# A change to a kernel

A Trainium2 kernel in raw Bass. Each change is traced through the code before it is run; then its result is given, and at the end why.

## The inputs

The reference program's inputs, by name, type and shape:

~~~text
x: float32 [8, 128, 512]
ctx_4096: float32 [8, 128, 512]
mask_1x1xSxS2_bk0: bool [1, 1, 128, 128]
mask_Bx1x4096_ff1: float32 [8, 1, 512]
g_xattn: float32 [2]
g_ffn: float32 [2]
L0_xattn_Wq: float32 [512, 4096]
L0_xattn_Wk: float32 [512, 1024]
L0_xattn_Wv: float32 [512, 1024]
L0_xattn_Wo: float32 [4096, 512]
L0_ffn_W_base: float32 [512, 512]
L0_ffn_b_base: float32 [512]
L0_ffn_lora_A: float32 [16, 8, 512]
L0_ffn_lora_B: float32 [16, 512, 8]
L0_ffn_router_W: float32 [16, 512]
L0_ffn_router_b: float32 [16]
L0_ffn_domain_prior: float32 [16]
L0_ffn_active: int32 [4]
L1_xattn_Wq: float32 [64, 128]
L1_xattn_bq: float32 [64]
L1_xattn_Wk: float32 [64, 128]
L1_xattn_bk: float32 [64]
L1_xattn_Wv: float32 [64, 128]
L1_xattn_bv: float32 [64]
L1_xattn_Wo: float32 [128, 64]
L1_xattn_bo: float32 [128]
L1_ffn_W_gate: float32 [512, 8]
L1_ffn_b_gate: float32 [8]
L1_ffn_W_e: float32 [8, 512, 512]
L1_ffn_b_e: float32 [8, 512]
~~~

## The kernel

This version passes the check below. Parts that the changes do not touch are left out, as marked.

~~~python
from contextlib import ExitStack
import concourse.bass as bass
from concourse import mybir
F32 = mybir.dt.float32
F32R = mybir.dt.float32r
U8 = mybir.dt.uint8
I32 = mybir.dt.int32
ALU = mybir.AluOpType
ACT = mybir.ActivationFunctionType
AX = mybir.AxisListType
P = 128
B = 8
D = 512
# ... lines 14 to 23 left out
H1, DH = 8, 8
E1 = H1 * DH
VA = DH + 1
PATCH = D // P
EX = 8
CREDIT = 4
INV_SQRT_DH = float(1.0 / DH**0.5)
def flamingo_gated_two_layers(nc, x, ctx, ctx_t, mask_tq, mask_b, g_xattn, g_ffn, wq0, wk0, wv0, wo0,
# ... lines 32 to 34 left out
    with ExitStack() as stack:
        def sem(name):
            return stack.enter_context(nc.semaphore(name))
# ... lines 38 to 41 left out
        def sb(name, shape, dt=F32):
            size = 4
            for n in shape[1:]:
                size *= n
            if dt is U8:
                size //= 4
            at = place[0]
# ... lines 49 to 57 stand in the diff
        at_xt = place[0]
        xt_hi = sb("xt_hi", [P, KT, N], F32R)
        xt_lo = sb("xt_lo", [P, KT, N], F32R)
        h = sb("h", [P, 2, D])
# ... lines 62 to 91 left out
        wk1 = sb("wk1", [P, 2, P])
        wv1 = sb("wv1", [P, E1])
        wo1 = sb("wo1", [E1, P])
        bq1 = sb("bq1", [P, 2])
# ... lines 96 to 102 stand in the diff
        bo1g = sb("bo1g", [P, 1])
        wg = sb("wg", [P, KT, EX])
        wg_hi = sb("wg_hi", [P, KT, EX], F32R)
        wg_lo = sb("wg_lo", [P, KT, EX], F32R)
# ... lines 107 to 112 left out
        wq_raw = over("wq_raw", [P, KT, D])
        wq_lo = sb("wq_lo", [P, KT, D], F32R)
        wk_hi = sb("wk_hi", [P, KT, P], F32R)
        wk_raw = over("wk_raw", [P, KT, P])
        wk_lo = sb("wk_lo", [P, KT, P], F32R)
        wv_hi = sb("wv_hi", [P, KT, 2 * P], F32R)
        wv_raw = over("wv_raw", [P, KT, 2 * P])
# ... lines 120 to 155 left out
        lg_inv = sb("lg_inv", [P, 2])
        alpha = sb("alpha", [P, 2, ET])
        assert place[0] <= at_2
        place[0] = at_1
# ... lines 160 to 176 stand in the diff
        v_aug = sb("v_aug", [P, 2, PATCH, H1, VA])
# ... lines 178 to 184 stand in the diff
        rank_b = sb("rank_b", [P, B, EX, EX])
# ... lines 186 to 192 stand in the diff
        wq_in, wk_in, wv_in, wo_in = sem("wq_in"), sem("wk_in"), sem("wv_in"), sem("wo_in")
        ones_ok, prep_v, prep_a, prep_mm = sem("ones_ok"), sem("prep_v"), sem("prep_a"), sem("prep_mm")
        cap_ok, gates_ok = sem("cap_ok"), sem("gates_ok")
        stat_ok, aggr_ok, eps_ok, rstd_ok = sem("stat_ok"), sem("aggr_ok"), sem("eps_ok"), sem("rstd_ok")
        h_ok, ht_mm, hth_ok, htl_ok = sem("h_ok"), sem("ht_mm"), sem("hth_ok"), sem("htl_ok")
        cth_ok, ctl_ok = sem("cth_ok"), sem("ctl_ok")
        wkh_ok, wkl_ok, wvh_ok, wvl_ok = sem("wkh_ok"), sem("wkl_ok"), sem("wvh_ok"), sem("wvl_ok")
        wqh_ok, wql_ok, wo_hi_ok, wo_lo_ok = sem("wqh_ok"), sem("wql_ok"), sem("wo_hi_ok"), sem("wo_lo_ok")
        kp_mm, vp_mm, qp_mm, rot_ok, rope_ok, v_ok = sem("kp_mm"), sem("vp_mm"), sem("qp_mm"), sem("rot_ok"), sem("rope_ok"), sem("v_ok")
        s_mm, th_ok, ex_ok, e_ok = sem("s_mm"), sem("th_ok"), sem("ex_ok"), sem("e_ok")
        pv_mm, rec_ok, at_ok, at_mm = sem("pv_mm"), sem("rec_ok"), sem("at_ok"), sem("at_mm")
        ah_ok, al_ok, wo_mm, x1_ok = sem("ah_ok"), sem("al_ok"), sem("wo_mm"), sem("x1_ok")
        wb_in, ar_in, lb_in = sem("wb_in"), sem("ar_in"), sem("lb_in")
        wbh_ok, wbl_ok, bbg_ok = sem("wbh_ok"), sem("wbl_ok"), sem("bbg_ok")
        z_mm, lg_ok, lgm_ok, lge_ok = sem("z_mm"), sem("lg_ok"), sem("lgm_ok"), sem("lge_ok")
        lgs_ok, lgi_ok, al2_ok, zw_ok = sem("lgs_ok"), sem("lgi_ok"), sem("al2_ok"), sem("zw_ok")
        zt_mm, zt_ok, yb_mm, y_mm, tb_ok, x2_ok = sem("zt_mm"), sem("zt_ok"), sem("yb_mm"), sem("y_mm"), sem("tb_ok"), sem("x2_ok")
# ... lines 210 to 216 stand in the diff
        gelu_ok, c2_mm, tc_ok, x3_ok = sem("gelu_ok"), sem("c2_mm"), sem("tc_ok"), sem("x3_ok")
        we_in = [sem("we_in0"), sem("we_in1")]
        be_in = [sem("be_in0"), sem("be_in1")]
        weh_ok, wel_ok, gate_mm, sel_ok, rank_ok = sem("weh_ok"), sem("wel_ok"), sem("gate_mm"), sem("sel_ok"), sem("rank_ok")
        y2_mm, td_ok, r_ok, x4_ok, out_done = sem("y2_mm"), sem("td_ok"), sem("r_ok"), sem("x4_ok"), sem("out_done")
# ... lines 222 to 224 left out
        HALF = N // 2
        def heads(t):
            return t.rearrange("p (a c) -> p a c", a=4)
        def bcast(t, n):
            return t.unsqueeze(1).to_broadcast([t.shape[0], n, t.shape[-1]])
# ... lines 230 to 234 left out
        def _(sp):
# ... lines 236 to 281 left out
            for b in range(2, B):
                sp.wait_ge(pq_mm, CREDIT + 5 * (b - 1))
                load_ctx(b, b % 2)
            for e in range(2, EX):
                sp.wait_ge(wel_ok, CREDIT + 4 * (e - 1))
                sp.wait_ge(td_ok, CREDIT + B * (e - 1))
                load_expert(e, e % 2)
            for b in range(B):
                sp.wait_ge(x4_ok, CREDIT + B * (EX - 1) + 1 + b)
                sp.dma_start(out[b], X[:, b, :]).then_inc(out_done, 16)
            sp.wait_ge(out_done, 16 * B)
# ... lines 293 to 299 stand in the diff
            nc.gpsimd.memset(v_ones[:, :, :, :], 1.0).then_inc(ones_ok, 1)
            def row_scale(n, b, j):
                gp.wait_ge(aggr_ok, CREDIT + B * n + b + 1)
                nc.gpsimd.tensor_tensor(var_eps[:, j:j + 1], mean_var[:, j, 1:2], ln_eps[:, :], ALU.add).then_inc(eps_ok, 1)
                nc.gpsimd.tensor_copy(mean[:, bass.ds(b, 1)], mean_var[:, j, 0:1])
                gp.wait_ge(eps_ok, CREDIT + B * n + b + 1)
                nc.gpsimd.tensor_tensor(rstd[:, bass.ds(b, 1)], var_eps[:, j:j + 1], minus_half[:, 0:1], ALU.pow).then_inc(rstd_ok, 1)
            def lo_part(dst, raw, hi, done):
                nc.gpsimd.tensor_tensor(dst, raw, hi.bitcast(F32), ALU.subtract).then_inc(done, 1)
            def wk_split(g):
                gp.wait_ge(wkh_ok, CREDIT + g + 1)
                lo_part(wk_lo[:, :, :], wk_raw[:, :, :], wk_hi[:, :, :], wkl_ok)
            def wv_split(p):
                gp.wait_ge(wvh_ok, CREDIT + p + 1)
                lo_part(wv_lo[:, :, :], wv_raw[:, :, :], wv_hi[:, :, :], wvl_ok)
            def wq_split(g, k):
                gp.wait_ge(wqh_ok, CREDIT + KT * g + k + 1)
                lo_part(wq_lo[:, k, :], wq_raw[:, k, :], wq_hi[:, k, :], wql_ok)
            def wo_split(g, k):
                gp.wait_ge(wo_hi_ok, CREDIT + G * g + k + 1)
                lo_part(wo_lo[:, k, :], wo_raw[:, k, :], wo_hi[:, k, :], wo_lo_ok)
            def rope_sum(g, r):
                gp.wait_ge(rot_ok, CREDIT + 10 * g + r + 1)
                if r < 2:
                    dst = k_t[:, r * HALF:(r + 1) * HALF]
                else:
                    half, head = divmod(r - 2, G)
                    dst = q_t[:, head, half * HALF:(half + 1) * HALF]
                nc.gpsimd.tensor_tensor(dst, rot_a[:, r % 2, :], rot_b[:, r % 2, :], ALU.add).then_inc(rope_ok, 1)
            def group(g, p, odd, last=False):
# ... lines 330 to 333 left out
                if last:
                    for b in range(B):
                        row_scale(1, b, b % 2)
                        if b < KT:
                            gp.wait_ge(wbh_ok, CREDIT + b + 1)
                            lo_part(wb_lo[:, b, :], wb_raw[:, b, :], wb_hi[:, b, :], wbl_ok)
                        if b == KT:
                            gp.wait_ge(wbh_ok, CREDIT + KT + 1)
# ... lines 342 to 356 left out
                if b >= KT:
                    wq_split(0, b - KT)
            with gp.Fori(0, PAIRS - 1) as p:
                group(2 * p, p, False)
# ... lines 361 to 367 stand in the diff
                gp.wait_ge(tb_ok, CREDIT + b + 1)
                nc.gpsimd.tensor_tensor(X[:, b, :], X[:, b, :], t_b[:, j, :], ALU.add).then_inc(x2_ok, 1)
            mixed(0, 0)
            with gp.Fori(0, (B - 2) // 2) as i:
                mixed(2 * i + 1, 1)
                row_scale(2, 2 * i, 0)
                mixed(2 * i + 2, 0)
                row_scale(2, 2 * i + 1, 1)
            mixed(B - 1, 1)
# ... lines 377 to 390 stand in the diff
                for j in range(2):
                    keys(2 * i + j, j)
            def expert_lo(e, j, k):
                gp.wait_ge(weh_ok, CREDIT + 4 * e + k + 1)
                lo_part(we_lo[j][:, k, :], we_raw[:, j, k, :], we_hi[j][:, k, :], wel_ok)
            def attended(b, j):
                gp.wait_ge(tc_ok, CREDIT + b + 1)
                nc.gpsimd.tensor_tensor(X[:, b, :], X[:, b, :], t_c[:, j, :], ALU.add).then_inc(x3_ok, 1)
# ... lines 399 to 401 left out
            with gp.Fori(0, (B - 2) // 2) as i:
# ... lines 403 to 409 left out
            with gp.Fori(0, EX // 2 - 1) as i:
# ... lines 411 to 417 left out
        def _(ac):
            small = [
# ... lines 420 to 422 left out
                (iota[:, :], c_iota), (aug[:, :], c_aug), (lower[:, :, :], c_lower),
# ... lines 424 to 429 left out
                (bg[:, :], bgate.unsqueeze(0).to_broadcast([P, EX])),
            ]
            assert len(small) == N_SMALL
# ... lines 433 to 439 stand in the diff
                ac.wait_ge(wk_in, 16 * g + 16)
                hi_part(wk_hi[:, :, :], wk_raw[:, :, :], wkh_ok)
            def wv_split(p):
# ... lines 443 to 453 left out
            def values(p, t):
                ac.wait_ge(vp_mm, CREDIT + 4 * p + t + 1)
                nc.scalar.activation(v_ones[:, 2 * t:2 * t + 2, :, 0:P], ps[:, t % 2, :].rearrange("p (b s n) -> p b s n", b=2, s=2),
                                     ACT.Copy, scale=tanh_g[:, 0:1]).then_inc(v_ok, 1)
# ... lines 458 to 472 left out
            for b in range(B):
                ac.wait_ge(ht_mm, CREDIT + b + 1)
                nc.scalar.activation(xt_hi[:, :, b * P:(b + 1) * P], heads(ps[:, 4 + b % 2, :]), ACT.Copy).then_inc(hth_ok, 1)
                if b >= 3 and b < 3 + KT:
                    wq_split(0, b - 3)
            def group(g, p, odd, last=False, first=False):
                for k in range(G):
                    wo_split(g, k)
                if not odd and not first:
                    for t in range(4):
                        values(p, t)
                def weights(b):
                    bank = ps[:, 2 + b % 2, :]
                    ac.wait_ge(s_mm, CREDIT + B * g + b + 1)
                    nc.scalar.activation(bank, bank, ACT.Tanh, scale=LOGIT_SCALE / CAP).then_inc(th_ok, 1)
                    ac.wait_ge(th_ok, CREDIT + B * g + b + 1)
                    nc.scalar.activation(bank, bank, ACT.Exp, scale=CAP).then_inc(ex_ok, 1)
                weights(0)
                weights(1)
                for b in range(B):
# ... lines 493 to 496 left out
                    nc.scalar.activation(at_hi[:, b % 2, :], ps[:, 6, :], ACT.Copy).then_inc(ah_ok, 1)
# ... lines 498 to 505 left out
                    elif b == 0:
                        wk_split(g + 1)
                    elif b < 1 + KT:
                        wq_split(g + 1, b - 1)
                    elif b == 1 + KT and odd:
                        wv_split(p + 1)
            group(0, 0, False, first=True)
            group(1, 0, True)
            with ac.Fori(1, PAIRS - 1) as p:
# ... lines 515 to 518 left out
            def row_hi(b, j):
                ac.wait_ge(ht_mm, CREDIT + B + b + 1)
                ac.wait_ge(yb_mm, CREDIT + b - 1)
                nc.scalar.activation(ht_hi[:, j, :], ps[:, j, :], ACT.Copy).then_inc(hth_ok, 1)
            def mix(b, j, more):
# ... lines 524 to 526 left out
                nc.scalar.activation(lg_e[:, j, :], lg[:, j, :], ACT.Exp, bias=lg_max[:, j:j + 1]).then_inc(lge_ok, 1)
                ac.wait_ge(zt_mm, CREDIT + b + 1)
                nc.scalar.activation(z_wt[:, j, :], ps[:, 6, 0:P], ACT.Copy).then_inc(zt_ok, 1)
            ac.wait_ge(ht_mm, CREDIT + B + 1)
            nc.scalar.activation(ht_hi[:, 0, :], ps[:, 0, :], ACT.Copy).then_inc(hth_ok, 1)
            with ac.Fori(0, B // 2 - 1) as i:
                for j in range(2):
# ... lines 534 to 546 stand in the diff
                nc.scalar.activation(p_t[:, u % 2, :], ps[:, 4 + u % 2, :], ACT.Copy).then_inc(pt_ok, 1)
            def out_turned(b, j):
                ac.wait_ge(ot_mm, CREDIT + b + 1)
                nc.scalar.activation(o_t[:, b, :], ps[0:E1, 6 + j, :], ACT.Copy).then_inc(ot_ev, 1)
            def batch(b, j, first=False, last=False):
                for u in range(H1):
                    ac.wait_ge(sb_ok, CREDIT + 8 * b + u + 1)
                    ac.wait_ge(pt_mm, CREDIT + 8 * b + u - 1)
                    nc.scalar.activation(p_w[:, u % 2, :], s_sub[:, u % 2, :], ACT.Exp, scale=INV_SQRT_DH).then_inc(p_ok, 1)
                    if u >= 1:
                        turned(b, u - 1)
                    elif not first:
# ... lines 559 to 568 stand in the diff
                batch(2 * i + 2, 0)
            batch(B - 1, 1, last=True)
            turned(B - 1, H1 - 1)
            out_turned(B - 1, 1)
            ac.wait_ge(ot_ev, CREDIT + B)
            def expert_hi(e, j, k):
# ... lines 575 to 577 left out
                hi_part(we_hi[j][:, k, :], we_raw[:, j, k, :], weh_ok)
            for b in range(B):
                nc.scalar.activation(o_t[:, b, :], o_t[:, b, :], ACT.Gelu).then_inc(gelu_ok, 1)
                if b == 1:
                    ac.wait_ge(we_in[0], 16)
                if 1 <= b < 1 + KT:
                    hi_part(we_hi[0][:, b - 1, :], we_raw[:, 0, b - 1, :], weh_ok)
            with ac.Fori(0, B // 2) as i:
                for j in range(2):
                    ac.wait_ge(ht_mm, CREDIT + 2 * B + 2 * i + j + 1)
                    nc.scalar.activation(xt_hi[:, :, bass.ds((2 * i + j) * P, P)], heads(ps[:, j, :]), ACT.Copy).then_inc(hth_ok, 1)
            def expert(e, j, more):
                for b in range(B):
                    if more and b < KT:
                        expert_hi(e + 1, 1 - j, b)
                    if b == 0:
                        ac.wait_ge(sel_ok, CREDIT + 1)
                    ac.wait_ge(td_ok, CREDIT + B * e + b + 1)
                    ac.wait_ge(x4_ok, CREDIT + B * e + b - 1)
                    nc.scalar.activation(r_d[:, b % 2, :], t_d[:, b % 2, :], ACT.Relu, scale=sel[:, b, bass.ds(e, 1)]).then_inc(r_ok, 1)
            with ac.Fori(0, EX // 2 - 1) as i:
                for j in range(2):
                    expert(2 * i + j, j, True)
            expert(EX - 2, 0, True)
            expert(EX - 1, 1, False)
        @block.vector
# ... lines 604 to 610 stand in the diff
                ve.wait_ge(stat_ok, CREDIT + B * n + b + 1)
                ve.wait_ge(rstd_ok, CREDIT + B * n + b - 1)
                nc.vector.bn_aggr(mean_var[:, j, :], stats[:, j, :]).then_inc(aggr_ok, 1)
            def normalise(b, j, done):
                nc.vector.tensor_scalar(h[:, j, :], X[:, b, :], mean[:, bass.ds(b, 1)], rstd[:, bass.ds(b, 1)],
                                        ALU.subtract, ALU.mult).then_inc(done, 1)
            for half in range(2):
                cols = slice(half * HALF, (half + 1) * HALF)
                for k in range(KT):
                    ve.wait_ge(cth_ok, CREDIT + KT * half + k + 1)
                    nc.vector.tensor_tensor(ct_lo[:, k, cols], q_t[:, k, cols], ct_hi[:, k, cols].bitcast(F32), ALU.subtract).then_inc(ctl_ok, 1)
            ve.wait_ge(consts_in, 16 * N_SMALL)
            nc.vector.tensor_scalar(prior_e[:, :], prior_b[:, :], 1e-12, None, ALU.add).then_inc(prep_v, 1)
# ... lines 624 to 627 left out
            nc.vector.tensor_scalar(bq1a[:, :], bq1[:, :], aug[:, 2:3], None, ALU.add).then_inc(prep_v, 1)
            nc.vector.tensor_scalar(bk1a[:, :], bk1[:, :], aug[:, 2:3], None, ALU.add).then_inc(prep_v, 1)
            step = 7
            ve.wait_ge(prep_v, CREDIT + step)
            nc.vector.tensor_tensor(wg_lo[:, :, :], wg[:, :, :], wg_hi[:, :, :].bitcast(F32), ALU.subtract).then_inc(prep_v, 1)
            for k in range(4):
                nc.vector.scalar_tensor_tensor(count[:, k + 1, :], iota[:, :], active_f[:, k:k + 1], count[:, k, :],
                                               ALU.is_equal, ALU.add).then_inc(prep_v, 1)
                ve.wait_ge(prep_v, CREDIT + step + k + 2)
            step += 5
            nc.vector.tensor_scalar(absent[:, :], count[:, 4, :], 0.5, BIG, ALU.is_gt, ALU.mult).then_inc(prep_v, 1)
            def rotate(g, r):
# ... lines 640 to 645 left out
                nc.vector.tensor_tensor(heads(rot_a[:, r % 2, :]), heads(bank), bcast(cos[:, :], 4), ALU.mult)
                nc.vector.tensor_tensor(heads(rot_b[0:64, r % 2, :]), heads(bank[64:128, :]), bcast(sin[64:128, :], 4), ALU.mult)
                nc.vector.tensor_tensor(heads(rot_b[64:128, r % 2, :]), heads(bank[0:64, :]), bcast(sin[0:64, :], 4),
                                        ALU.mult).then_inc(rot_ok, 1)
            def turned(n, b, bank):
                ve.wait_ge(hth_ok, CREDIT + B * n + b + 1)
                nc.vector.tensor_tensor(xt_lo[:, :, b * P:(b + 1) * P], heads(ps[:, bank, :]),
                                        xt_hi[:, :, b * P:(b + 1) * P].bitcast(F32), ALU.subtract).then_inc(htl_ok, 1)
# ... lines 654 to 664 left out
            nc.vector.tensor_tensor(route_1[:, :], log_prior[:, :], rb[:, :], ALU.add).then_inc(prep_v, 1)
            ve.wait_ge(prep_v, CREDIT + step + 2)
            nc.vector.tensor_scalar(absent2[:, :], absent[:, :], -BIG, None, ALU.add).then_inc(prep_v, 1)
            ve.wait_ge(prep_v, CREDIT + step + 3)
            nc.vector.tensor_tensor(route_bias[:, :], route_1[:, :], absent2[:, :], ALU.add).then_inc(prep_v, 1)
            ve.wait_ge(prep_mm, CREDIT + 1)
            nc.vector.tensor_scalar(cap[:, :], ps[:, 7, 0:P], 0.5, TINY, ALU.is_lt, ALU.mult).then_inc(prep_v, 1)
            ve.wait_ge(prep_v, CREDIT + step + 5)
            nc.vector.scalar_tensor_tensor(cap[:, :], maskf[:, :], BIG, cap[:, :], ALU.mult, ALU.add).then_inc(cap_ok, 1)
            ve.wait_ge(cap_ok, CREDIT + 1)
            def group(g, last=False):
                def mask(b):
                    ve.wait_ge(ex_ok, CREDIT + B * g + b + 1)
                    ve.wait_ge(pv_mm, CREDIT + B * g + b - 1)
                    nc.vector.tensor_tensor(heads(e_w[:, b % 2, :]), heads(ps[:, 2 + b % 2, :]), bcast(cap[:, :], G),
                                            ALU.min).then_inc(e_ok, 1)
                def scale(b):
# ... lines 682 to 687 left out
                    nc.vector.tensor_tensor(attn[:, b % 2, :].rearrange("p (a c n) -> p a c n", a=2, c=2), o[:, :, :, 0:P],
                                            inv.unsqueeze(3).to_broadcast([P, 2, 2, P]), ALU.mult).then_inc(at_ok, 1)
                def lo_of(b):
                    ve.wait_ge(ah_ok, CREDIT + B * g + b + 1)
                    ve.wait_ge(wo_mm, CREDIT + B * g + b - 1)
                    nc.vector.tensor_tensor(at_lo[:, b % 2, :], ps[:, 6, :], at_hi[:, b % 2, :].bitcast(F32),
                                            ALU.subtract).then_inc(al_ok, 1)
                def add(b):
                    ve.wait_ge(wo_mm, CREDIT + B * g + b + 1)
                    nc.vector.tensor_tensor(X[:, b, :], ps[:, 7, :], X[:, b, :], ALU.add).then_inc(x1_ok, 1)
# ... lines 698 to 704 left out
                scale(0)
# ... lines 706 to 708 left out
                for b in range(1, B):
                    scale(b)
                    if b + 2 < B:
                        mask(b + 2)
                    add(b - 1)
# ... lines 714 to 718 left out
                add(B - 1)
            with ve.Fori(0, LAST) as g:
# ... lines 721 to 724 left out
            nc.vector.tensor_scalar(bbg[:, :], bb[:, :], tanh_g[:, 2:3], None, ALU.mult).then_inc(bbg_ok, 1)
            row_stats(1, B - 1, 1, x1_ok, B * LAST)
            ve.wait_ge(bbg_ok, CREDIT + 1)
            def mix_lo(b, j):
                ve.wait_ge(hth_ok, CREDIT + B + b + 1)
                nc.vector.tensor_tensor(ht_lo[:, j, :], ps[:, j, :], ht_hi[:, j, :].bitcast(F32), ALU.subtract).then_inc(htl_ok, 1)
            def mixed(b, j):
                ve.wait_ge(y_mm, CREDIT + b + 1)
                ve.wait_ge(x2_ok, CREDIT + b - 1)
                nc.vector.scalar_tensor_tensor(t_b[:, j, :], ps[:, 4 + j, :], tanh_g[:, 2:3], bbg[:, :], ALU.mult, ALU.add).then_inc(tb_ok, 1)
            def mix(b, j, first=False, last=False):
                ve.wait_ge(z_mm, CREDIT + b + 1)
                nc.vector.tensor_tensor(lg[:, j, :], ps[:, 2 + j, P:ZR], route_bias[:, :], ALU.add).then_inc(lg_ok, 1)
# ... lines 738 to 741 left out
                ve.wait_ge(lge_ok, CREDIT + b + 1)
                nc.vector.tensor_tensor_reduce(out=lg_n[:, j, :], in0=lg_e[:, j, :], in1=count[:, 4, :], scale=1.0, scalar=0.0,
                                               op0=ALU.mult, op1=ALU.add, accum_out=lg_sum[:, j:j + 1]).then_inc(lgs_ok, 1)
# ... lines 745 to 747 left out
                nc.vector.tensor_scalar(alpha[:, j, :], lg_n[:, j, :], lg_inv[:, j:j + 1], 2.0, ALU.mult, ALU.mult).then_inc(al2_ok, 1)
                ve.wait_ge(al2_ok, CREDIT + b + 1)
                nc.vector.tensor_tensor(z_w[:, j, :].rearrange("p (e r) -> p e r", e=ET),
                                        ps[:, 2 + j, 0:P].rearrange("p (e r) -> p e r", e=ET),
                                        alpha[:, j, :].unsqueeze(2).to_broadcast([P, ET, RANK]), ALU.mult).then_inc(zw_ok, 1)
                if b + 2 < B:
                    first_rows(b + 2, j)
                if not first:
# ... lines 756 to 762 left out
            mix(0, 0, first=True)
# ... lines 764 to 767 left out
            def rows(b, j):
                ve.wait_ge(rstd_ok, CREDIT + B * 2 + b + 1)
                normalise(b, j, hc_ok)
                nc.vector.tensor_scalar(m_mul[:, j, :], mask_bb[:, b, :], 0.0, aug[:, 0:1], ALU.is_gt, ALU.mult).then_inc(mm_ok, 1)
# ... lines 772 to 777 stand in the diff
                                        ps[:, 0, 0:PATCH * E1].rearrange("p (a h d) -> p a h d", a=PATCH, h=H1),
                                        bv1_b[:, :].rearrange("p (h d) -> p h d", h=H1).unsqueeze(1).to_broadcast([P, PATCH, H1, DH]),
                                        ALU.add).then_inc(cv_ok, 1)
            def row_max(b, u):
                ve.wait_ge(s2_mm, CREDIT + 8 * b + u + 1)
                nc.vector.tensor_reduce(s_max[:, u % 2, :], heads(ps[:, 2 + u % 2, :]), AX.X, ALU.max).then_inc(mx_ok, 1)
            def less_max(b, u):
                ve.wait_ge(mx_ok, CREDIT + 8 * b + u + 1)
                ve.wait_ge(p_ok, CREDIT + 8 * b + u - 1)
                nc.vector.tensor_tensor(heads(s_sub[:, u % 2, :]), heads(ps[:, 2 + u % 2, :]),
                                        s_max[:, u % 2, :].unsqueeze(2).to_broadcast([P, 4, P]), ALU.subtract).then_inc(sb_ok, 1)
            def over_sums(b, j):
                o = ps[:, 6 + j, 0:PATCH * H1 * VA].rearrange("p (a n) -> p a n", n=VA)
                ve.wait_ge(pv2_mm, CREDIT + 8 * b + 8)
                nc.vector.reciprocal(o_inv[:, j, :], o[:, :, DH]).then_inc(oi_ok, 1)
# ... lines 793 to 825 stand in the diff
                ve.wait_ge(c2_mm, CREDIT + b + 1)
                ve.wait_ge(x3_ok, CREDIT + b - 1)
                nc.vector.scalar_tensor_tensor(t_c[:, j, :], ps[:, 2 + j, :], bo1g[:, 0:1], mask_bb[:, b, :],
                                               ALU.add, ALU.mult).then_inc(tc_ok, 1)
# ... lines 830 to 834 left out
            row_stats(3, 0, 0, x3_ok)
            output(2, 0)
            row_stats(3, 1, 1, x3_ok)
            final_rows(0, 0)
            for b in range(3, B + 3):
                if b < B:
                    output(b, b % 2)
                if b - 1 < B:
                    row_stats(3, b - 1, (b - 1) % 2, x3_ok)
# ... lines 844 to 847 left out
            nc.vector.tensor_tensor(gl[:, :, :], ps[:, 3, 0:B * EX].rearrange("p (b e) -> p b e", b=B), bcast(bg[:, :], B), ALU.add).then_inc(rank_ok, 1)
            ve.wait_ge(rank_ok, CREDIT + 1)
            other = gl[:, :, :].unsqueeze(2).to_broadcast([P, B, EX, EX])
            mine = gl[:, :, :].unsqueeze(3).to_broadcast([P, B, EX, EX])
            nc.vector.tensor_tensor(rank_a[:, :, :, :], other, mine, ALU.is_gt).then_inc(rank_ok, 1)
            nc.vector.tensor_tensor(rank_b[:, :, :, :], other, mine, ALU.is_equal).then_inc(rank_ok, 1)
            ve.wait_ge(rank_ok, CREDIT + 3)
            nc.vector.tensor_tensor(rank_b[:, :, :, :], rank_b[:, :, :, :], lower[:, :, :].unsqueeze(1).to_broadcast([P, B, EX, EX]), ALU.mult).then_inc(rank_ok, 1)
            ve.wait_ge(rank_ok, CREDIT + 4)
            nc.vector.tensor_tensor(rank_a[:, :, :, :], rank_a[:, :, :, :], rank_b[:, :, :, :], ALU.add).then_inc(rank_ok, 1)
            ve.wait_ge(rank_ok, CREDIT + 5)
            nc.vector.tensor_reduce(rank[:, :, :], rank_a[:, :, :, :], AX.X, ALU.add).then_inc(rank_ok, 1)
            ve.wait_ge(rank_ok, CREDIT + 6)
            nc.vector.tensor_scalar(sel[:, :, :], rank[:, :, :], 1.5, 0.5, ALU.is_lt, ALU.mult).then_inc(sel_ok, 1)
            def expert(e, j):
                ve.wait_ge(be_in[j], 8 * (e - j) + 16)
                def update(b):
                    ve.wait_ge(r_ok, CREDIT + B * e + b + 1)
                    nc.vector.scalar_tensor_tensor(X[:, b, :], r_d[:, b % 2, :], tanh_g[:, 3:4], X[:, b, :],
                                                   ALU.mult, ALU.add).then_inc(x4_ok, 1)
                for b in range(B):
                    ve.wait_ge(y2_mm, CREDIT + B * e + b + 1)
                    ve.wait_ge(r_ok, CREDIT + B * e + b - 1)
                    nc.vector.tensor_tensor(t_d[:, b % 2, :], ps[:, 4 + b % 4, :], be_b[:, j, :], ALU.add).then_inc(td_ok, 1)
# ... lines 872 to 874 left out
            with ve.Fori(0, EX // 2) as i:
# ... lines 876 to 878 left out
        def _(pe):
            start_counts(pe, (ot_mm, prep_mm, ht_mm, kp_mm, vp_mm, qp_mm, yb_mm, s_mm, pv_mm, at_mm, wo_mm, z_mm, zt_mm, y_mm, pq_mm, s2_mm,
                              pt_mm, pv2_mm, c2_mm, gate_mm, y2_mm))
            def product(dst, pairs, start=True, stop=True):
                n = len(pairs)
                for k, (w_hi, w_lo, x_hi, x_lo) in enumerate(pairs):
                    nc.tensor.matmul(dst, w_hi, x_hi, start=start and k == 0, stop=False)
                    nc.tensor.matmul(dst, w_hi, x_lo, start=False, stop=False)
                    last = nc.tensor.matmul(dst, w_lo, x_hi, start=False, stop=stop and k == n - 1)
# ... lines 888 to 900 left out
            def value_tile(p, t):
# ... lines 902 to 907 left out
                for c in range(2):
                    rows = slice((2 * t + c) * P, (2 * t + c + 1) * P)
                    last = product(ps[:, t % 2, c * 2 * P:(c + 1) * 2 * P],
                                   [(ct_hi[:, k, rows], ct_lo[:, k, rows], wv_hi[:, k, :], wv_lo[:, k, :]) for k in range(KT)])
# ... lines 912 to 925 left out
            def group(g, p, odd, last=False, first=False):
                def query_tile(q):
                    half, head = divmod(q, G)
                    cols, rows = slice(half * HALF, (half + 1) * HALF), slice(head * P, (head + 1) * P)
                    if q == 0:
                        pe.wait_ge(wql_ok, CREDIT + KT * (g + 1))
                    if first and head == 0:
# ... lines 933 to 935 left out
                    elif odd:
# ... lines 937 to 939 left out
                    product(ps[:, q % 2, :], [(wq_hi[:, k, rows], wq_lo[:, k, rows], xt_hi[:, k, cols], xt_lo[:, k, cols])
# ... lines 941 to 972 left out
                if not odd and not first:
# ... lines 974 to 994 left out
            group(0, 0, False, first=True)
            group(1, 0, True)
            with pe.Fori(1, PAIRS - 1) as p:
# ... lines 998 to 1003 left out
            def lora(b, j):
                pe.wait_ge(zw_ok, CREDIT + b + 1)
                pe.wait_ge(zt_ok, CREDIT + b)
                nc.tensor.transpose(ps[:, 6, 0:P], z_w[:, j, :], ident[:, :]).then_inc(zt_mm, 1)
            def lora_out(b, j):
                pe.wait_ge(zt_ok, CREDIT + b + 1)
                nc.tensor.matmul(ps[:, 4 + j, :], z_wt[:, j, :], lb[:, :], start=False, stop=True).then_inc(y_mm, 1)
            def mix(b, j, first=False, last=False):
# ... lines 1012 to 1015 left out
                rows = [(ht_hi[:, j, k * P:(k + 1) * P], ht_lo[:, j, k * P:(k + 1) * P]) for k in range(KT)]
                product(ps[:, 2 + j, 0:ZR], [(*rows[k], ar_hi[:, k, :], ar_lo[:, k, :]) for k in range(KT)]).then_inc(z_mm, 1)
                if not first:
                    lora(b - 1, 1 - j)
                pe.wait_ge(tb_ok, CREDIT + b - 1)
                product(ps[:, 4 + j, :], [(*rows[k], wb_hi[:, k, :], wb_lo[:, k, :]) for k in range(KT)], stop=False).then_inc(yb_mm, 1)
                if not first:
                    lora_out(b - 1, 1 - j)
            turn_rows(1, 0, 0, 0)
            mix(0, 0, first=True)
            with pe.Fori(0, (B - 2) // 2) as i:
# ... lines 1027 to 1029 left out
            lora(B - 1, 1)
            lora_out(B - 1, 1)
            def proj(b, j, n):
                if n == 0:
# ... lines 1034 to 1042 stand in the diff
                else:
                    pe.wait_ge(ctxs_in[j], 8 * (b - j) + 16)
                    for a in range(PATCH):
                        last = nc.tensor.matmul(ps[:, 0, a * E1:(a + 1) * E1], ctx_s[:, j, a * P:(a + 1) * P], wv1[:, :], start=True, stop=True)
                last.then_inc(pq_mm, 1)
# ... lines 1048 to 1054 stand in the diff
            def turn(b, u):
                pe.wait_ge(p_ok, CREDIT + 8 * b + u + 1)
                pe.wait_ge(pt_ok, CREDIT + 8 * b + u - 1)
                for n in range(4):
                    last = nc.tensor.transpose(ps[:, 4 + u % 2, n * P:(n + 1) * P], p_w[:, u % 2, n * P:(n + 1) * P], ident[:, :])
                last.then_inc(pt_mm, 1)
            def weighted(b, j, u):
                patch, grp = divmod(u, 2)
                if u == 0:
                    pe.wait_ge(cv_ok, CREDIT + b + 1)
                    pe.wait_ge(ot_ev, CREDIT + b - 1)
                pe.wait_ge(pt_ok, CREDIT + 8 * b + u + 1)
                for n in range(4):
                    head = 4 * grp + n
# ... lines 1069 to 1072 left out
            def turn_out(b, j):
                pe.wait_ge(on_ok, CREDIT + b + 1)
                for a in range(PATCH):
                    last = nc.tensor.matmul(ps[0:E1, 6 + j, a * P:(a + 1) * P], o_n[:, j, a * E1:(a + 1) * E1], ident[:, :],
                                            start=True, stop=True)
                last.then_inc(ot_mm, 1)
            def batch(b, j, first=False, last=False):
                for u in range(H1):
                    if u + 2 < H1:
# ... lines 1082 to 1089 stand in the diff
                        turn(b - 1, H1 - 1)
                    if u >= 2:
                        weighted(b, j, u - 2)
                    elif not first:
                        weighted(b - 1, 1 - j, H1 - 2 + u)
                    if u == 4 and not first:
                        turn_out(b - 1, 1 - j)
            for n in range(5):
                proj(0, 0, n)
            scores(0, 0, 0)
            scores(0, 0, 1)
            batch(0, 0, first=True)
            with pe.Fori(0, (B - 2) // 2) as i:
                batch(2 * i + 1, 1)
                batch(2 * i + 2, 0)
            batch(B - 1, 1, last=True)
# ... lines 1106 to 1109 left out
            def output(b, j):
                pe.wait_ge(gelu_ok, CREDIT + b + 1)
                pe.wait_ge(tc_ok, CREDIT + b - 1)
# ... lines 1113 to 1119 left out
            def expert(e, j, b):
                pe.wait_ge(td_ok, CREDIT + B * e + b - 3)
# ... lines 1122 to 1132 left out
            pe.wait_ge(wel_ok, CREDIT + 4)
            for b in range(B):
                expert(0, 0, b)
            with pe.Fori(0, EX // 2 - 1) as i:
                pe.wait_ge(wel_ok, CREDIT + 8 * i + 8)
                for b in range(B):
                    expert(2 * i + 1, 1, b)
                pe.wait_ge(wel_ok, CREDIT + 8 * i + 12)
                for b in range(B):
                    expert(2 * i + 2, 0, b)
            pe.wait_ge(wel_ok, CREDIT + 4 * EX)
            for b in range(B):
                expert(EX - 1, 1, b)
def _constants():
    import numpy as np
    inv_freq = np.float32(1.0) / np.float32(10000.0) ** (np.arange(0, P, 2, dtype=np.float32) / np.float32(P))
# ... lines 1149 to 1160 stand in the diff
        "aug": aug, "iota": np.broadcast_to(np.arange(ET, dtype=np.float32), (P, ET)), "lower": lower,
    }
def kernel(x, ctx_4096, mask_1x1xSxS2_bk0, mask_Bx1x4096_ff1, g_xattn, g_ffn, L0_xattn_Wq, L0_xattn_Wk, L0_xattn_Wv,
           L0_xattn_Wo, L0_ffn_W_base, L0_ffn_b_base, L0_ffn_lora_A, L0_ffn_lora_B, L0_ffn_router_W, L0_ffn_router_b,
           L0_ffn_domain_prior, L0_ffn_active, L1_xattn_Wq, L1_xattn_bq, L1_xattn_Wk, L1_xattn_bk, L1_xattn_Wv,
           L1_xattn_bv, L1_xattn_Wo, L1_xattn_bo, L1_ffn_W_gate, L1_ffn_b_gate, L1_ffn_W_e, L1_ffn_b_e):
    import concourse.bacc as bacc
    import numpy as np
    from concourse.bass_utils import run_bass_kernel_spmd
# ... lines 1170 to 1176 stand in the diff
        ("x", x), ("ctx", ctx_4096), ("ctx_t", np.asarray(ctx_4096).reshape(N, D).T),
        ("mask_tq", np.asarray(mask_1x1xSxS2_bk0)[0, 0].T), ("mask_b", mask_Bx1x4096_ff1),
        ("g_xattn", g_xattn), ("g_ffn", g_ffn), ("wq0", L0_xattn_Wq), ("wk0", L0_xattn_Wk), ("wv0", L0_xattn_Wv),
        ("wo0", L0_xattn_Wo), ("wbase_t", np.asarray(L0_ffn_W_base).T), ("bbase", L0_ffn_b_base),
        ("lora_a_t", np.asarray(L0_ffn_lora_A).reshape(ET * RANK, D).T),
        ("lora_b", np.asarray(L0_ffn_lora_B).transpose(0, 2, 1).reshape(ET * RANK, D)),
        ("router_t", np.asarray(L0_ffn_router_W).T), ("router_b", L0_ffn_router_b), ("prior", L0_ffn_domain_prior),
        ("active", L0_ffn_active),
        ("wq1p", pad_heads(np.asarray(L1_xattn_Wq).T)), ("bq1p", pad_heads(L1_xattn_bq).T),
        ("wk1p", pad_heads(np.asarray(L1_xattn_Wk).T)), ("bk1p", pad_heads(L1_xattn_bk).T),
        ("wv1t", np.asarray(L1_xattn_Wv).T), ("bv1", L1_xattn_bv), ("wo1t", np.asarray(L1_xattn_Wo).T), ("bo1", L1_xattn_bo),
        ("wgate", L1_ffn_W_gate), ("bgate", L1_ffn_b_gate), ("we", L1_ffn_W_e), ("be", L1_ffn_b_e),
        ("c_ident", c["ident"]), ("c_cos", c["cos"]), ("c_sin", c["sin"]), ("c_aug", c["aug"]), ("c_iota", c["iota"]),
# ... lines 1190 to 1193 left out
    for name, a in arrays:
        a = np.ascontiguousarray(a)
        feed["in_" + name] = a
        args.append(nc.dram_tensor("in_" + name, a.shape, mybir.dt.from_np(a.dtype), kind="ExternalInput").ap())
# ... lines 1198 to 1200 left out
~~~

## The check

Each version is built for the chip and then run in the instruction-level simulator with its race detector on. The run must end, and the outputs must be finite and agree with the reference within bounds. A version can fail by a data race, a semaphore race, a deadlock, NaN or inf, wrong values, a read of memory that it has not written, or a refusal by the build. The simulator fills memory that was never written with NaN and refuses most reads of bytes that still belong to an earlier tile.

## Change 1, to the kernel above

~~~diff
--- before.py
+++ after.py
@@ -49,9 +49,9 @@
             place[0] = at + (size + 31) // 32 * 32
             assert place[0] <= base + ARENA, (name, place[0] - base)
             return nc.alloc_sbuf_tensor_at(name, shape, dt, offset=at)
-        def over(name, shape):
+        def over(name, shape, dt=F32):
             at = place[0]
-            raw = sb(name, shape)
+            raw = sb(name, shape, dt)
             place[0] = at
             return raw
         X = sb("X", [P, B, D])
@@ -96,7 +96,7 @@
         bk1 = sb("bk1", [P, 2])
         bv1_b = sb("bv1_b", [P, E1])
         bo1_c = sb("bo1_c", [P, 1])
-        aug = sb("aug", [P, 3])
+        aug = sb("aug", [P, 5])
         bq1a = sb("bq1a", [P, 2])
         bk1a = sb("bk1a", [P, 2])
         wo1g = sb("wo1g", [E1, P])
@@ -160,17 +160,21 @@
         we_raw = sb("we_raw", [P, 2, KT, D])
         we_hi = [sb(f"we_hi{j}", [P, KT, D], F32R) for j in range(2)]
         we_lo = [sb(f"we_lo{j}", [P, KT, D], F32R) for j in range(2)]
+        q_raw = over("q_raw", [P, 2, D])
         t_d = sb("t_d", [P, 2, D])
+        q_rnd = over("q_rnd", [P, 2, D], F32R)
         r_d = sb("r_d", [P, 2, D])
         assert place[0] <= at_2
         place[0] = at_2
         ctx_s = sb("ctx_s", [P, 2, D])
         mask_bb = sb("mask_bb", [P, B, D])
-        q_pad = sb("q_pad", [P, 2, 2, D])
+        q_pad = sb("q_pad", [P, 2, 2, D], F32R)
         k_raw = sb("k_raw", [P, 2, D])
+        k_rnd = sb("k_rnd", [P, 2, D], F32R)
         m_mul = sb("m_mul", [P, 2, D])
         m_full = sb("m_full", [P, 2, D])
         s_max = sb("s_max", [P, 2, 4])
+        t_c = over("t_c", [P, 2, D])
         s_sub = sb("s_sub", [P, 2, D])
         p_w = sb("p_w", [P, 2, D])
         p_t = sb("p_t", [P, 2, D])
@@ -178,7 +182,6 @@
         o_inv = sb("o_inv", [P, 2, PATCH * H1])
         o_n = sb("o_n", [P, 2, PATCH * E1])
         o_t = sb("o_t", [E1, B, D])
-        t_c = sb("t_c", [P, 2, D])
         be_b = sb("be_b", [P, 2, D])
         gl = sb("gl", [P, B, EX])
         rank_a = sb("rank_a", [P, B, EX, EX])
@@ -186,7 +189,7 @@
         rank = sb("rank", [P, B, EX])
         sel = sb("sel", [P, B, EX])
         place[0] = at_xt
-        k_blk = sb("k_blk", [P, 2, 2, PATCH, 4, P])
+        k_blk = sb("k_blk", [P, 2, 2, PATCH, 4, P], F32R)
         assert place[0] <= at_xt + 8 * KT * N
         ps = stack.enter_context(nc.psum_tensor("ps", [P, 8, 512], F32))
         consts_in, x_in, ctxt_in = sem("consts_in"), [sem(f"x_in{k}") for k in range(4)], [sem(f"ctxt_in{k}") for k in range(2)]
@@ -210,7 +213,8 @@
         ctxs_in = [sem("ctxs_in0"), sem("ctxs_in1")]
         maskb_in, kz_ok, va_ok = sem("maskb_in"), sem("kz_ok"), sem("va_ok")
         hc_ok, mm_ok, mf_ok = sem("hc_ok"), sem("mm_ok"), sem("mf_ok")
-        pq_mm, pq_ev, cv_ok, kb_ok = sem("pq_mm"), sem("pq_ev"), sem("cv_ok"), sem("kb_ok")
+        pq_mm, cv_ok, kb_ok = sem("pq_mm"), sem("cv_ok"), sem("kb_ok")
+        k_ev, kr_ok, q_ev, qr_ok, qs_ok = sem("k_ev"), sem("kr_ok"), sem("q_ev"), sem("qr_ok"), sem("qs_ok")
         s2_mm, mx_ok, sb_ok, p_ok = sem("s2_mm"), sem("mx_ok"), sem("sb_ok"), sem("p_ok")
         wo1_ok, ot_mm, ot_ev = sem("wo1_ok"), sem("ot_mm"), sem("ot_ev")
         pt_mm, pt_ok, pv2_mm, oi_ok, on_ok = sem("pt_mm"), sem("pt_ok"), sem("pv2_mm"), sem("oi_ok"), sem("on_ok")
@@ -293,7 +297,7 @@
         @block.gpsimd
         def _(gp):
             start_counts(gp, (ones_ok, eps_ok, rstd_ok, wkl_ok, wvl_ok, wql_ok, wo_lo_ok, rope_ok, wbl_ok, x2_ok, kz_ok,
-                              va_ok, kb_ok, wel_ok))
+                              va_ok, kb_ok, qs_ok, wel_ok))
             nc.gpsimd.memset(ln_eps[:, :], LN_EPS)
             nc.gpsimd.memset(minus_half[:, :], -0.5).then_inc(ones_ok, 1)
             nc.gpsimd.memset(ones[:, :], 1.0).then_inc(ones_ok, 1)
@@ -361,7 +365,7 @@
                 group(2 * p + 1, p, True)
             group(KV - 2, PAIRS - 1, False)
             group(KV - 1, PAIRS - 1, True, last=True)
-            nc.gpsimd.memset(k_blk[:, :, :, :, :, :], 0.0).then_inc(kz_ok, 1)
+            nc.gpsimd.memset(k_blk[:, :, :, :, :, :].bitcast(F32), 0.0).then_inc(kz_ok, 1)
             gp.wait_ge(x1_ok, CREDIT + B * KV)
             nc.gpsimd.memset(v_aug[:, :, :, :, :], 1.0).then_inc(va_ok, 1)
             def mixed(b, j):
@@ -377,14 +381,17 @@
             row_scale(2, B - 2, 0)
             row_scale(2, B - 1, 1)
             def keys(b, j):
-                gp.wait_ge(mf_ok, CREDIT + b + 1)
                 for grp in range(2):
-                    gp.wait_ge(pq_ev, CREDIT + 4 * b + grp + 1)
+                    gp.wait_ge(kr_ok, CREDIT + 2 * b + grp + 1)
+                    gp.wait_ge(qs_ok, CREDIT + 2 * b + grp)
                     for hd in range(4):
                         part = slice(32 * hd, 32 * hd + 32)
                         last = nc.gpsimd.tensor_tensor(
-                            k_blk[part, j, grp, :, hd, :], heads(k_raw[part, grp, :]), heads(m_full[part, j, :]), ALU.mult)
+                            k_blk[part, j, grp, :, hd, :], heads(k_raw[part, grp, :]), heads(k_rnd[part, grp, :].bitcast(F32)), ALU.subtract)
                     last.then_inc(kb_ok, 1)
+                    gp.wait_ge(kb_ok, CREDIT + 2 * b + grp + 1)
+                    gp.wait_ge(qr_ok, CREDIT + 2 * b + grp + 1)
+                    nc.gpsimd.tensor_tensor(q_pad[:, j, grp, :], q_raw[:, grp, :], q_rnd[:, grp, :].bitcast(F32), ALU.subtract).then_inc(qs_ok, 1)
             gp.wait_ge(kz_ok, CREDIT + 1)
             gp.wait_ge(rstd_ok, CREDIT + 3 * B)
             with gp.Fori(0, B // 2) as i:
@@ -433,7 +440,7 @@
             for dst, src in small:
                 ac.dma_start(dst, src).then_inc(consts_in, 16)
             start_counts(ac, (ot_ev, prep_a, gates_ok, hth_ok, cth_ok, wkh_ok, wvh_ok, wqh_ok, wo_hi_ok, v_ok, th_ok, ex_ok, ah_ok, wbh_ok,
-                              lge_ok, zt_ok, pq_ev, p_ok, pt_ok, gelu_ok, weh_ok, r_ok))
+                              lge_ok, zt_ok, q_ev, kr_ok, qr_ok, p_ok, pt_ok, gelu_ok, weh_ok, r_ok))
             def hi_part(dst, raw, done):
                 nc.scalar.activation(dst, raw, ACT.Copy).then_inc(done, 1)
             def wk_split(g):
@@ -534,13 +541,17 @@
                     mix(2 * i + j, j, True)
             mix(B - 2, 0, True)
             mix(B - 1, 1, False)
-            def proj_out(b, j, n):
-                dst, bias = ((k_raw[:, 0, :], bk1a[:, 0:1]), (k_raw[:, 1, :], bk1a[:, 1:2]),
-                             (q_pad[:, j, 0, :], bq1a[:, 0:1]), (q_pad[:, j, 1, :], bq1a[:, 1:2]))[n]
-                ac.wait_ge(pq_mm, CREDIT + 5 * b + n + 1)
-                if n < 2:
-                    ac.wait_ge(kb_ok, CREDIT + 2 * b - 1 + n)
-                nc.scalar.activation(dst, ps[:, n % 2, :], ACT.Identity, bias=bias).then_inc(pq_ev, 1)
+            def round_keys(b, grp):
+                ac.wait_ge(k_ev, CREDIT + 2 * b + grp + 1)
+                ac.wait_ge(kb_ok, CREDIT + 2 * b - 1 + grp)
+                nc.scalar.activation(k_rnd[:, grp, :], k_raw[:, grp, :], ACT.Copy, scale=aug[:, 4:5]).then_inc(kr_ok, 1)
+            def queries(b, grp):
+                ac.wait_ge(pq_mm, CREDIT + 5 * b + grp + 3)
+                ac.wait_ge(qs_ok, CREDIT + 2 * b - 1 + grp)
+                nc.scalar.activation(q_raw[:, grp, :], ps[:, grp, :], ACT.Identity, bias=bq1a[:, grp:grp + 1]).then_inc(q_ev, 1)
+            def round_queries(b, grp):
+                ac.wait_ge(q_ev, CREDIT + 2 * b + grp + 1)
+                nc.scalar.activation(q_rnd[:, grp, :], q_raw[:, grp, :], ACT.Copy, scale=aug[:, 3:4]).then_inc(qr_ok, 1)
             def turned(b, u):
                 ac.wait_ge(pt_mm, CREDIT + 8 * b + u + 1)
                 ac.wait_ge(pv2_mm, CREDIT + 8 * b + u - 1)
@@ -559,10 +570,17 @@
                         turned(b - 1, H1 - 1)
                     if u == 4 and not first:
                         out_turned(b - 1, 1 - j)
-                    if not last and 2 <= u <= 5:
-                        proj_out(b + 1, 1 - j, u - 2)
-            for n in range(4):
-                proj_out(0, 0, n)
+                    if not last:
+                        after_proj(b + 1, u)
+            def after_proj(b, u):
+                if u in (0, 1):
+                    round_keys(b, u)
+                if u in (1, 2):
+                    queries(b, u - 1)
+                if u in (2, 3):
+                    round_queries(b, u - 2)
+            for u in range(4):
+                after_proj(0, u)
             batch(0, 0, first=True)
             with ac.Fori(0, (B - 2) // 2) as i:
                 batch(2 * i + 1, 1)
@@ -604,7 +622,7 @@
         def _(ve):
             start_counts(ve, (wo1_ok, ctl_ok, prep_v, cap_ok, stat_ok, aggr_ok, h_ok, htl_ok, rot_ok, e_ok, rec_ok, at_ok, al_ok,
                               x1_ok, bbg_ok, lg_ok, lgm_ok, lgs_ok, lgi_ok, al2_ok, zw_ok, tb_ok, hc_ok, mm_ok, mf_ok,
-                              cv_ok, mx_ok, sb_ok, oi_ok, on_ok, tc_ok, x3_ok, sel_ok, rank_ok, td_ok, x4_ok))
+                              cv_ok, k_ev, mx_ok, sb_ok, oi_ok, on_ok, tc_ok, x3_ok, sel_ok, rank_ok, td_ok, x4_ok))
             def row_stats(n, b, j, ready, before=0):
                 ve.wait_ge(ready, 16 if n == 0 else CREDIT + before + b + 1)
                 nc.vector.bn_stats(stats[:, j, :], X[:, b, :]).then_inc(stat_ok, 1)
@@ -772,6 +790,13 @@
             def factors(b, j):
                 ve.wait_ge(mm_ok, CREDIT + b + 1)
                 nc.vector.tensor_scalar(m_full[:, j, :], m_mul[:, j, :], aug[:, 1:2], None, ALU.add).then_inc(mf_ok, 1)
+            def masked_keys(b, j, grp):
+                ve.wait_ge(pq_mm, CREDIT + 5 * b + grp + 1)
+                ve.wait_ge(kb_ok, CREDIT + 2 * b - 1 + grp)
+                if grp == 0:
+                    ve.wait_ge(mf_ok, CREDIT + b + 1)
+                nc.vector.scalar_tensor_tensor(k_raw[:, grp, :], ps[:, grp, :], bk1a[:, grp:grp + 1], m_full[:, j, :],
+                                               ALU.add, ALU.mult).then_inc(k_ev, 1)
             def values(b, j):
                 ve.wait_ge(pq_mm, CREDIT + 5 * b + 5)
                 nc.vector.tensor_tensor(v_aug[:, j, :, :, 0:DH],
@@ -793,33 +818,41 @@
                 ve.wait_ge(oi_ok, CREDIT + b + 1)
                 nc.vector.tensor_tensor(o_n[:, j, :].rearrange("p (a d) -> p a d", d=DH), o[:, :, 0:DH],
                                         o_inv[:, j, :].unsqueeze(2).to_broadcast([P, PATCH * H1, DH]), ALU.mult).then_inc(on_ok, 1)
-            def batch(b, j, first=False, last=False):
+            def batch(b, j, first=False, before_last=False, last=False):
                 for u in range(H1):
                     row_max(b, u)
                     less_max(b, u)
-                    if u == 0 and not last:
-                        rows(b + 1, 1 - j)
-                    if u == 1 and not last:
-                        factors(b + 1, 1 - j)
+                    if u in (0, 1) and not last:
+                        masked_keys(b + 1, 1 - j, u)
                     if u == 2 and not first:
                         over_sums(b - 1, 1 - j)
-                    if u == 6 and not last:
+                    if u == 4 and not last:
                         values(b + 1, 1 - j)
+                    if u == 5 and not before_last:
+                        rows(b + 2, j)
+                    if u == 6 and not before_last:
+                        factors(b + 2, j)
             ve.wait_ge(maskb_in, 16 * B)
             rows(0, 0)
             factors(0, 0)
+            rows(1, 1)
+            factors(1, 1)
             mixed(B - 1, 1)
             row_stats(2, B - 2, 0, x2_ok)
             row_stats(2, B - 1, 1, x2_ok)
+            masked_keys(0, 0, 0)
+            masked_keys(0, 0, 1)
             ve.wait_ge(va_ok, CREDIT + 1)
             values(0, 0)
             nc.vector.tensor_scalar(wo1g[:, :], wo1[:, :], tanh_g[0:E1, 1:2], None, ALU.mult).then_inc(wo1_ok, 1)
             nc.vector.tensor_scalar(bo1g[:, :], bo1_c[:, :], tanh_g[:, 1:2], None, ALU.mult).then_inc(wo1_ok, 1)
             batch(0, 0, first=True)
-            with ve.Fori(0, (B - 2) // 2) as i:
+            with ve.Fori(0, (B - 4) // 2) as i:
                 batch(2 * i + 1, 1)
                 batch(2 * i + 2, 0)
-            batch(B - 1, 1, last=True)
+            batch(B - 3, 1)
+            batch(B - 2, 0, before_last=True)
+            batch(B - 1, 1, before_last=True, last=True)
             over_sums(B - 1, 1)
             ve.wait_ge(wo1_ok, CREDIT + 2)
             def output(b, j):
@@ -1034,9 +1067,11 @@
                     pe.wait_ge(hc_ok, CREDIT + b + 1)
                     pe.wait_ge(cv_ok, CREDIT + b)
                 elif n == 1:
-                    pe.wait_ge(pq_ev, CREDIT + 4 * b)
+                    pe.wait_ge(q_ev, CREDIT + 2 * b)
+                elif n < 4:
+                    pe.wait_ge(k_ev, CREDIT + 2 * b + n - 1)
                 else:
-                    pe.wait_ge(pq_ev, CREDIT + 4 * b + n - 1)
+                    pe.wait_ge(q_ev, CREDIT + 2 * b + 1)
                 if n < 4:
                     w = (wk1, wk1, wq1, wq1)[n]
                     last = nc.tensor.matmul(ps[:, n % 2, :], w[:, n % 2, :], h[:, j, :], start=True, stop=True)
@@ -1048,7 +1083,7 @@
             def scores(b, j, u):
                 if u < 2:
                     pe.wait_ge(kb_ok, CREDIT + 2 * b + u + 1)
-                    pe.wait_ge(pq_ev, CREDIT + 4 * b + 3 + u)
+                    pe.wait_ge(qs_ok, CREDIT + 2 * b + u + 1)
                 pe.wait_ge(sb_ok, CREDIT + 8 * b + u - 1)
                 nc.tensor.matmul(ps[:, 2 + u % 2, :], q_pad[:, j, u % 2, (u // 2) * P:(u // 2 + 1) * P],
                                  k_blk[:, j, u % 2, u // 2, :, :], start=True, stop=True).then_inc(s2_mm, 1)
@@ -1082,8 +1117,11 @@
                         scores(b, j, u + 2)
                     elif not last:
                         scores(b + 1, 1 - j, u + 2 - H1)
-                    if not last and 1 <= u <= 5:
-                        proj(b + 1, 1 - j, u - 1)
+                    if not last and u == 0:
+                        proj(b + 1, 1 - j, 0)
+                        proj(b + 1, 1 - j, 1)
+                    if not last and 1 <= u <= 3:
+                        proj(b + 1, 1 - j, u + 1)
                     if u >= 1:
                         turn(b, u - 1)
                     elif not first:
@@ -1149,12 +1187,14 @@
     phase = np.arange(P, dtype=np.float32)[None, :] * np.tile(inv_freq, 2)[:, None]
     sin = np.sin(phase)
     sin[P // 2:] *= -1.0
-    aug = np.zeros((P, 3), np.float32)
+    aug = np.zeros((P, 5), np.float32)
     row = np.arange(P) % 32
     penalty = np.float32(1e9 * DH**0.5)
-    aug[:, 0] = np.where(row == DH, penalty, 1.0)
-    aug[:, 1] = np.where(row == DH, -penalty, 0.0)
-    aug[:, 2] = row == DH
+    aug[:, 0] = np.where(row == 3 * DH, penalty, 1.0)
+    aug[:, 1] = np.where(row == 3 * DH, -penalty, 0.0)
+    aug[:, 2] = row == 3 * DH
+    aug[:, 3] = row // DH == 2
+    aug[:, 4] = row // DH == 1
     lower = np.broadcast_to(np.tril(np.ones((EX, EX), np.float32), -1), (P, EX, EX))
     return {
         "ident": np.eye(P, dtype=np.float32), "cos": np.cos(phase).astype(np.float32), "sin": sin.astype(np.float32),
@@ -1170,7 +1210,8 @@
     def pad_heads(w):
         w = np.asarray(w)
         wide = np.zeros(w.shape[:-1] + (2, 4, 32), w.dtype)
-        wide[..., :DH] = w.reshape(w.shape[:-1] + (2, 4, DH))
+        for part in range(3):
+            wide[..., part * DH:(part + 1) * DH] = w.reshape(w.shape[:-1] + (2, 4, DH))
         return wide.reshape(w.shape[:-1] + (2, P))
     c = _constants()
     arrays = [
~~~

### Trace

1. The diff in order.
- `over` gains `dt`.
- `aug` goes from 3 to 5 columns.
- `q_raw` overlays `t_d` and `q_rnd` overlays `r_d`.
- `q_pad` and `k_blk` become F32R, `k_rnd` is new, and `t_c` moves onto `s_sub`.
- `pq_ev` gives way to `k_ev, kr_ok, q_ev, qr_ok, qs_ok`, with matching `start_counts`.
- The `k_blk` memset is bitcast.
- Pool `keys` subtracts instead of multiplying.
- ScalarE gets `round_keys`, `queries` and `round_queries`.
- VectorE gets `masked_keys`, and `rows`/`factors` run two batches ahead.
- TensorE `proj` and `scores` have new waits and places.
- The constants and `pad_heads` hold three copies.

2. Space. `aug` takes 20 bytes against 12, both padded to 32. `k_rnd` adds 2·512·4 = 4096 bytes, and `t_c` as an overlay gives back 4096, so `be_b` and everything after it keep their offsets. `q_raw` and `q_rnd` reset `place[0]`. No growth.

3. Arithmetic. Per head, rows 0-7, 8-15 and 16-23 hold copies, and row 24 holds the penalty. `aug[:, 4]` is 1 on rows 8-15, so `k_raw - k_rnd` gives k_hi, k_lo, k_hi (the F32R write rounds the untouched copies). `aug[:, 3]` is 1 on rows 16-23, giving q_hi, q_hi, q_lo. The sum is hi·hi + hi·lo + lo·hi, as `product` does elsewhere. Row 24: padded weights are zero, `aug[:, 2]` gives 1 in `bq1a` and `bk1a`, and `m_full` is 0 or -penalty, so q·k is 0 or -penalty. Rows 25-31 stay zero. The mask now multiplies in `masked_keys`, `(ps + bk1a) * m_full`, the old product. Values hold.

4. Operands. `scalar_tensor_tensor` has one PSUM tensor input and one SBUF tensor. Pool touches SBUF only, with equal start partitions 32·hd. `Copy` with a pointer scale has a printed use in `values`. Both score operands are F32R. Does the memset through `.bitcast(F32)` feed an F32R matmul with words no F32R instruction wrote? It does, but they are zeros, exact in any rounding; the Trainium skill does not say whether a build check objects. This stays a risk.

5. Overlays. `q_raw` lies at `at_1` + 49152 (three 16384-byte blocks), over layer 0 buffers. First write: `queries(0, 0)`, after `pq_mm` CREDIT+3. TensorE's `proj(0,0,2)` waits `k_ev` CREDIT+1, and VectorE's `masked_keys(0,0,0)` follows `mixed(B - 1, 1)` and `row_stats(2, B - 1, 1, x2_ok)`, which waits for the last Pool add. Layer 0 mixing is over by then. `t_d` and `r_d` come after all scores, hence after the last `qs_ok`. `t_c` is written after `over_sums(B-1)` waits `pv2_mm` 64, behind every `p_ok`; the readers of `s_sub` are done.

6. PSUM banks 0 and 1 for batch b. n=0 waits `cv_ok` b (old values read from bank 0). n=1 waits `q_ev` 2b (old q1 read from bank 1). n=2 and 3 wait `k_ev` 2b+1 and 2b+2. n=4 waits `q_ev` 2b+1. Each previous reader is covered. At b=0, `hc_ok` comes from `rows(0)`, after VectorE's last bank 0/1 reads in `mix_lo(7)`, which themselves waited `hth_ok`.

7. Slot reuse. `k_raw[grp]`: the wait `kb_ok` 2b-1+grp is the count after `(b-1, grp)`; that Pool step waited `kr_ok`, so ScalarE is done as well. `k_rnd` has the same wait. `q_raw` waits `qs_ok` 2b-1+grp, which also covers `q_rnd`, written later on the same queue. `k_blk[j]` and `q_pad[j]` for b=2 could meet scores of b=0: the `proj(2, ...)` increment behind `kr_ok` is queued after all scores of batch 0, and the Trainium skill's TensorE page states matmuls complete in program order. Ordered.

8. Lookahead. `rows(b + 2, j)` overwrites `h[:, j]`, last read by `proj(b, j, 3)`; VectorE already passed `values(b)`, which waits `pq_mm` 5b+5. `m_full[:, j]` was last read by `masked_keys(b)`, earlier on VectorE than the `m_mul` write whose `mm_ok` `factors(b + 2)` waits for. Batches emitted are 0, then 1-4 in two trips, 5, 6, 7; rows 0 and 1 come first, then 2 to 7 from batches 0 to 5. Batch 6 still does keys and values for 7. Counts agree. `rows(1, 1)` ahead of `mixed(7)`: `rstd_ok` 2B+2 comes in Pool's first trip after `mixed(2, 0)`, needing early `tb_ok` and `aggr_ok`. No cycle. `h[:, 1]` is free because `mix(7)` waited `z_mm`.

9. `values(b + 1)` moved to u=4. It overwrites `v_aug[1-j]`, read by `weighted(b-1, 7)`. `over_sums(b-1)` at u=2 waits `pv2_mm` 8b, so the read is finished. At b=0 the slot is fresh after `va_ok`.

10. Deadlock, middle trip b=3. TensorE u=0: `scores(3,2)` waits `sb_ok` 25, given by `less_max(3,0)` before `masked_keys(4,0)` blocks; then projections 0 and 1 need `hc_ok` 5, `cv_ok` 4 and `q_ev` 8, all from batch 2 or earlier. VectorE u=0 and u=1 release `k_ev` 9 and 10. TensorE u=1 runs projection 2, then `turn(3,0)`, freeing ScalarE's `turned(3,0)`, after which `queries(4,0)` has its product. TensorE u=3 needs `q_ev` 9 from ScalarE u=1. VectorE u=4 needs projection 4 from u=3. Pool gets `kr_ok` and `qr_ok` by ScalarE u=3; `scores(4,0)` at u=6 needs `kb_ok` and `qs_ok` 9. No wait points forward. The prologue follows the same sequence; the last batch skips all of it on all queues.

11. Credits. `k_ev` is in VectorE's list, `q_ev, kr_ok, qr_ok` in ScalarE's, `qs_ok` in Pool's, each incremented only there. The first wait, `qs_ok` CREDIT-1, is satisfied. `pq_ev` has no printed remaining use.

12. Own-queue reads. ScalarE waits `q_ev` before `round_queries`; VectorE waits `mf_ok` (group 0) before `m_full`. `aug` and `bq1a` reach ScalarE behind VectorE's `k_ev`, after `consts_in`.

13. Weighing. No fault was found. The riskiest new access is the early `q_raw` write over layer 0 memory, closed by `pe.wait_ge(k_ev, CREDIT + 2 * b + n - 1)`. The remaining doubt is a build refusal over the FP32 memset behind an F32R operand. A pass is the forecast.

Verdict before the run: it passes the check (chance of passing: 77 in 100).

### Result

The version passed the check. It also gave the right result on a Trainium2 chip.

## Why change 1 passed

A near version failed with a data race:

~~~text
RaceCondition: Serialization hazard (Pool instruction with Q7 core 0 reading SBUF partitions 32-47 then Pool instruction with Q7 core 2 reading SBUF partitions 32-47): the earlier instruction is Pool instruction #254 and engine Pool is only synchronized with Pool instructions through #252 when the current instruction issues; two Q7 cores both reading, or both writing, the same 16 SBUF partitions at the same time can corrupt data and hang the Pool engine (seen on trn2 hardware). Make the Pool engine wait for the earlier instruction's completion before it issues the current one.
Earlier instruction:
[cut]
~~~

From that version to this one:

~~~diff
--- before.py
+++ after.py
@@ -384,4 +384,5 @@
                 for grp in range(2):
                     gp.wait_ge(kr_ok, CREDIT + 2 * b + grp + 1)
+                    gp.wait_ge(qs_ok, CREDIT + 2 * b + grp)
                     for hd in range(4):
                         part = slice(32 * hd, 32 * hd + 32)
@@ -389,4 +390,5 @@
                             k_blk[part, j, grp, :, hd, :], heads(k_raw[part, grp, :]), heads(k_rnd[part, grp, :].bitcast(F32)), ALU.subtract)
                     last.then_inc(kb_ok, 1)
+                    gp.wait_ge(kb_ok, CREDIT + 2 * b + grp + 1)
                     gp.wait_ge(qr_ok, CREDIT + 2 * b + grp + 1)
                     nc.gpsimd.tensor_tensor(q_pad[:, j, grp, :], q_raw[:, grp, :], q_rnd[:, grp, :].bitcast(F32), ALU.subtract).then_inc(qs_ok, 1)
~~~

The tightest place is Pool's `keys`. Each head subtraction starts at partition `32 * hd`, so for `hd` = 1 Q7 core 0 reads partitions 32-47. The following `q_pad` subtraction spans all 128 partitions from 0, so core 2 reads 32-47. The tensors differ, but the partitions are the same.

The deciding rule comes from the message: two Q7 cores must not both read the same 16 partitions at the same time. The Trainium skill's GPSIMD page supplies the ground: consecutive Pool instructions are no barrier between cores.

The near version lacked `gp.wait_ge(kb_ok, CREDIT + 2 * b + grp + 1)`. Its only wait there, on `qr_ok`, is raised by ScalarE and says nothing of the head subtractions. The message's core 0 then core 2 on 32-47 fits the `hd` = 1 subtraction, likely #254, followed by `q_pad`. The added line waits for `last`, the fourth subtraction. Each core takes its instructions in order, so the earlier three are finished too.

The reverse pair is `q_pad`, then the next group's heads. `gp.wait_ge(qs_ok, CREDIT + 2 * b + grp)` closes it; a version with only the `kb_ok` line was not run.

In the kernel before the change, `keys` held only head operations on disjoint partitions, mapped alike in every group, with no full-width operation between them.

The trace in hindsight. The forecast was right. The deciding Pool risk was never examined: step 12 checks own-queue reads on ScalarE and VectorE only, and step 13 names the `q_raw` overlay as the riskiest access. The two Pool waits on Pool's own semaphores go unexplained. The waits on slots, banks and counts in steps 6 to 10 recount correctly.

No step's conclusion is false here, but step 4's "equal start partitions 32·hd" holds for the head subtractions alone: the `q_pad` subtraction starts at partition 0.

Steps 5 and 6 rest partly on left-out layer 0 lines. The pass settles step 4's open doubt: the build accepts the FP32 memset through `.bitcast(F32)` behind the F32R operand.

To carry over. When a full-width Pool operation is added beside Pool operations that start at other partitions, map the Q7 cores from each operand's start partition and check that Pool waits for the earlier one's completion in both directions, even if the two only read and touch different tensors.
